# A change to a kernel

A Trainium2 kernel in raw Bass. Each change is traced through the code before it is run; then its result is given, and at the end why.

## The inputs

From the reference program:

~~~python
kernel_name = 'mk_adj_resnorm_d1_adj_r2_5933f7'
_drawn_inputs = setup_inputs
def setup_inputs(seed: int=0):
    np.random.seed(seed)
    _w = jnp.asarray
    def _rec_inputs():
        import jax
        import jax.numpy as jnp
        _gk = jax.random.key(seed)
        x = -0.0001538 + 1 * jax.random.normal(jax.random.fold_in(_gk, 1), (8, 1024, 384), jnp.float32)
        _a = jax.random.bernoulli(jax.random.fold_in(_gk, 2), 0.0078125, (8, 1024, 1024))
        _a = jnp.logical_or(_a, jnp.eye(1024, dtype=bool))
        adj = _a
        return (x, adj)
    x, adj = _rec_inputs()
    def _L0_gnn_setup():
        import jax, jax.numpy as jnp
        import numpy as np
        B, S, H = (4, 1024, 384)
        NUM_HEADS = 6
        HEAD_SIZE = H // NUM_HEADS
        NEG = -9000000000000000.0
        def _heads(x):
            b, s, _ = x.shape
            return x.reshape(b, s, NUM_HEADS, HEAD_SIZE).transpose(0, 2, 1, 3)
        key = jax.random.key(seed)
        ks = jax.random.split(key, 10)
        seq_inputs = jax.random.normal(ks[0], (B, S, H), dtype=jnp.float32)
        gm = jax.random.randint(ks[1], (B, S, S), 0, 2) > 0
        graph_mask = gm | jnp.eye(S, dtype=bool)[None]
        sc = 1.0 / np.sqrt(H)
        Wq = jax.random.normal(ks[2], (H, H), dtype=jnp.float32) * sc
        bq = jnp.zeros((H,), dtype=jnp.float32)
        Wk = jax.random.normal(ks[3], (H, H), dtype=jnp.float32) * sc
        bk = jnp.zeros((H,), dtype=jnp.float32)
        Wv = jax.random.normal(ks[4], (H, H), dtype=jnp.float32) * sc
        bv = jnp.zeros((H,), dtype=jnp.float32)
        Wf = jax.random.normal(ks[5], (H, H), dtype=jnp.float32) * sc
        bf = jnp.zeros((H,), dtype=jnp.float32)
        return {'seq_inputs': seq_inputs, 'Wq': Wq, 'bq': bq, 'Wk': Wk, 'bk': bk, 'Wv': Wv, 'bv': bv, 'Wf': Wf, 'bf': bf, 'graph_mask': graph_mask}
    _L0_gnn_all = _L0_gnn_setup()
    _L0_gnn_in = {k: v for k, v in _L0_gnn_all.items() if k in ('Wq', 'bq', 'Wk', 'bk', 'Wv', 'bv', 'Wf', 'bf')}
    del _L0_gnn_all
    return {'x': x, 'adj': adj, 'L0_gnn_Wq': _L0_gnn_in['Wq'], 'L0_gnn_bq': _L0_gnn_in['bq'], 'L0_gnn_Wk': _L0_gnn_in['Wk'], 'L0_gnn_bk': _L0_gnn_in['bk'], 'L0_gnn_Wv': _L0_gnn_in['Wv'], 'L0_gnn_bv': _L0_gnn_in['bv'], 'L0_gnn_Wf': _L0_gnn_in['Wf'], 'L0_gnn_bf': _L0_gnn_in['bf']}
def setup_inputs(seed=0):
    import zlib
    import numpy as np
    out = dict(_drawn_inputs(seed))
    spreads = {'L0_gnn_bq': (0.0, 0.1),
     'L0_gnn_bk': (0.0, 0.1),
     'L0_gnn_bv': (0.0, 0.1),
     'L0_gnn_bf': (0.0, 0.1)}
    factors = {}
    for name, (base, spread) in spreads.items():
        noise = np.random.default_rng([zlib.crc32(name.encode()), seed]).standard_normal(out[name].shape)
        drawn = base * np.exp(spread * noise) if base else spread * noise
        out[name] = jnp.asarray(drawn.astype(out[name].dtype))
    for name, factor in factors.items():
        out[name] = (out[name] * factor).astype(out[name].dtype)
    return out
~~~

## The kernel

This version passes the check below. Parts that the changes do not touch are left out, as marked.

~~~python
from contextlib import ExitStack
import concourse.bass as bass
from concourse import mybir
F32 = mybir.dt.float32
F32R = mybir.dt.float32r
BF16 = mybir.dt.bfloat16
I32 = mybir.dt.int32
U16 = mybir.dt.uint16
U8 = mybir.dt.uint8
ALU = mybir.AluOpType
ACT = mybir.ActivationFunctionType
P = 128
HALF = 512
BIG = 2.0 ** 53
EPS = 1e-5
HUGE = 3.0e38
HEADS = 6
ROOT_MAGIC = 0x5F3759DF
NEWTON_STEPS = 3
ROOT_OPS = 4 * NEWTON_STEPS + 2
STEPS = 48
AHEAD = 11
PARTS = ("before", "first", "loop", "last", "after")
JOBS = ([(25, 1, ("x", 0)), (25, 1, ("x", 1)), (26, 1, ("x", 2)), (26, 1, ("x", 3)),
         (28, 1, ("x", 4)), (28, 1, ("x", 5)), (29, 1, ("x", 6)), (29, 1, ("x", 7)),
         (31, 1, ("k", 0, 0)), (32, 1, ("k", 0, 1)), (35, 1, ("k", 1, 0)), (37, 1, ("k", 1, 1)),
         (12, 0, ("k", 2, 0)), (15, 0, ("k", 2, 1)),
         (33, 1, ("q", 0)), (41, 1, ("q", 1)), (1, 0, ("q", 2)), (9, 0, ("q", 3)), (17, 0, ("q", 4)), (24, 0, ("q", 5)),
         (44, 1, ("v", 0)), (45, 1, ("v", 1)), (47, 1, ("v", 2)), (0, 0, ("v", 3)), (2, 0, ("v", 4)),
         (3, 0, ("v", 5)), (4, 0, ("v", 6)), (5, 0, ("v", 7))]
        + [(s, -1, ("p", n)) for n, s in enumerate((7, 8, 10, 11, 16, 19, 20, 21))]
        + [(46, 1, ("n", 0))] + [(8 * blk - 2, 0, ("n", blk)) for blk in range(1, 6)])
EXTRAS = ([(s, -1, ("load res", g)) for g, s in enumerate((1, 1, 12, 15))]
          + [(s, -1, ("residual", g)) for g, s in enumerate((4, 5, 14, 17))]
          + [(s, -1, ("root", g)) for g, s in enumerate((9, 12, 20, 22))]
          + [(s, -1, ("normalise", g)) for g, s in enumerate((10, 13, 21, 23))]
          + [(s, -1, ("store", g)) for g, s in enumerate((10, 13, 21, 23))]
          + [(s, 1, ("load x", g)) for g, s in enumerate((12, 12, 25, 26))]
          + [(s, 1, ("load adj", c)) for c, s in enumerate((27, 32, 35, 41))]
          + [(s, 1, ("mask", n)) for n, s in enumerate((30, 31, 33, 34, 39, 40, 43, 44))]
          + [(39, 1, ("turn adj", 0)), (47, 1, ("turn adj", 1))])
def in_batch(step):
    return step // STEPS, step % STEPS
def slot(s):
    def at(kind, step):
        db, t = in_batch(step)
        return (kind, db, t)
    def block_at(kind, first, *more):
        db, t = in_batch(s - first)
        return [(kind, db, (t // 8,) + more)] if t % 8 == 0 else []
    events = [at("seed", s + 1), ("scores", 0, s), ("exp", 0, s), at("max", s + AHEAD)]
    events += block_at("split", -3)
    events += block_at("sums", 10)
    events += [at("mix", s - 2)]
    events += block_at("raw", 9)
    events += [(job[0], db, job) for where, db, job in JOBS if where == s]
    for chunk in range(4):
        events += block_at("inverse", 11 + chunk, chunk)
    events += block_at("context", 14)
    events += block_at("context parts", 15)
    events += [at("add", s - 1)] if (s - 1) % 8 else []
    events += [(job[0], db, job) for where, db, job in EXTRAS if where == s]
    return events
def part(name):
    kept = {"before": (1,), "first": (0, 1), "loop": (-1, 0, 1), "last": (-1, 0), "after": (-1,)}[name]
    events = [e for s in range(STEPS) for e in slot(s) if e[1] in kept]
    if name == "before":
        for w, ahead_of in ((1, "k"), (0, "q"), (2, "v")):
            at = [e[0] for e in events].index(ahead_of)
            events.insert(at, ("weight", 1, w))
        events.append(("weight", 1, 3))
    return events
MISC = ("x", "k", "q", "v", "p", "n", "sums")
COUNTS = {"misc": MISC, "split job": ("x", "k", "q"), "seed": ("seed",), "scores": ("scores",), "exp": ("exp",),
# ... lines 75 to 79 left out
    def __init__(self, batches):
        self.batches = batches
        self.seen = {}
        parts = [("before", -1), ("first", 0)] + [("loop", b) for b in range(1, batches - 1)]
        for name, b in parts + [("last", batches - 1), ("after", batches)]:
            for kind, db, what in part(name):
                names = [n for n, kinds in COUNTS.items() if kind in kinds]
                if kind in ("load x", "load res", "store", "turn adj"):
                    names.append((kind, what[1] % 2))
                for n in names:
                    numbers = self.seen.setdefault(n, {})
                    numbers[(b + db, kind, what)] = len(numbers) + 1
    def through(self, at, counted, kind, db, what, preset=0):
        reg, b = at
        numbers = self.seen[counted]
        if reg is None:
            return numbers.get((b + db, kind, what), 0) + preset
        counts = [numbers.get((c + b + db, kind, what), 0) + preset for c in range(self.batches - 2)]
        stride = counts[1] - counts[0]
        assert counts == [counts[0] + c * stride for c in range(self.batches - 2)] and counts[0] > 0
        return reg * stride + counts[0]
def graph_attention(nc, x, adj, wq, bq, wk, bk, wv, bv, wf, bf, out):
    BATCH, S, H = x.shape
    FT = H // P
    TT = S // P
    HS = H // HEADS
    assert (S, H, HS, FT) == (1024, 384, 64, 3)
    SCALE = -1.0 / 8.0
# ... lines 108 to 111 left out
    with ExitStack() as ctx:
        def sb(name, shape, dt):
            return ctx.enter_context(nc.sbuf_tensor(name, shape, dt))
        def ps(name, shape):
            return ctx.enter_context(nc.psum_tensor(name, shape, F32))
        def sem(name):
            return ctx.enter_context(nc.semaphore(name))
        weight_hi = sb("weight_hi", [P, 4, FT, H], F32R)
        weight_lo = sb("weight_lo", [P, 4, FT, H], F32R)
        xt_hi = sb("xt_hi", [P, FT, S], F32R)
        xt_lo = sb("xt_lo", [P, FT, S], F32R)
        k_hi = sb("k_hi", [P, 3, S], F32R)
        k_lo = sb("k_lo", [P, 3, S], F32R)
        q_hi = sb("q_hi", [P, 3, HALF], F32R)
        q_lo = sb("q_lo", [P, 3, HALF], F32R)
        v_all = sb("v_all", [P, TT, H], F32)
        max_cols = sb("max_cols", [P, 4, P], F32R)
        max_rows = sb("max_rows", [P, 2, HALF], F32R)
        prob = sb("prob", [P, 4, 2, HALF], F32)
        prob_sum = sb("prob_sum", [P, 2, HALF], F32)
        x_in = sb("x_in", [P, 2, 2, H], F32)
        res = sb("res", [P, 2, 2, H], F32)
        adj_in = sb("adj_in", [P, 2, S], U8)
        mask = sb("mask", [P, TT, S], BF16)
        adj_t = sb("adj_t", [P, 4, S], U16)
        raw = sb("raw", [P, HALF], F32)
        inv_rows = sb("inv_rows", [P, HALF], F32)
        context = sb("context", [P, 2, 3, S], F32R)
        ident = sb("ident", [P, P], F32)
        ident_r = sb("ident_r", [P, P], F32R)
        minus_ones = sb("minus_ones", [P, P], F32R)
        ones = sb("ones", [P, HS], F32)
# ... lines 144 to 147 left out
        bv_rows = sb("bv_rows", [P, H], F32)
# ... lines 149 to 154 left out
        shift = sb("shift", [P, 2, 2], F32)
        score_ps = ps("score_ps", [P, 2, 2, HALF])
        max_ps = ps("max_ps", [P, 2, HALF])
        context_ps = ps("context_ps", [P, HALF])
        misc_ps = ps("misc_ps", [P, HALF])
        context_hi, context_lo = context[:, 0], context[:, 1]
        prob_flat = prob[:].rearrange("p a b c -> p (a b c)")
        res_flat = res[:].rearrange("p a b c -> p (a b c)")
        weight_raw = [flat[:, n * FT * H:(n + 1) * FT * H].rearrange("p (t h) -> p t h", t=FT)
                      for flat, n in ((prob_flat, 0), (prob_flat, 1), (prob_flat, 2), (res_flat, 0))]
        adj_t_bytes = adj_t[:].bitcast(U8).rearrange("p c (q e) -> p c q e", e=2)
        weights_in = [sem(f"weights_in{w}") for w in range(4)]
        qk_biases_in = sem("qk_biases_in")
# ... lines 168 to 170 left out
        weights_done = sem("weights_done")
        bits_set = sem("bits_set")
# ... lines 173 to 194 left out
        job_done = sem("job_done")
        hi_done = sem("hi_done")
        job_out = sem("job_out")
# ... lines 198 to 207 left out
        def through(at, counted, kind, db, what, preset=0):
            return order.through(at, counted, kind, db, what, preset)
        def step_through(at, kind, db, step):
            more, t = in_batch(step)
            return order.through(at, kind, kind, db + more, t)
        def block_through(at, kind, db, blk, *more):
            back, blk = blk // 6, blk % 6
            return order.through(at, kind, kind, db + back, (blk,) + more)
        def misc_before(at, kind, db, what):
            return through(at, "misc", kind, db, what) + (-1)
        def added_through(at, db, step):
            return step_through(at, "add", db, step + 1 if step % 8 == 0 else step)
        def run(engine, body):
            body("before", (None, -1))
            body("first", (None, 0))
            with engine.Fori(0, BATCH - 2) as c:
                body("loop", (c, 1))
            body("last", (None, BATCH - 1))
            body("after", (None, BATCH))
        def batch_index(at, db):
            reg, b = at
            return b + db if reg is None else reg + (b + db)
        block = ctx.enter_context(nc.Block())
        @block.sync
        def _(sp):
            def load_weight(w, src):
                sp.dma_start(weight_raw[w], src.rearrange("(t p) n -> p t n", p=P)).then_inc(weights_in[w], 16)
            def load_rest():
                load_weight(0, wq)
                for n, bias in enumerate((bq, bk)):
                    sp.dma_start(bias_raw[:, n, :], bias.rearrange("(t p) -> p t", p=P),
                                 allow_slow_non_contiguous=True).then_inc(qk_biases_in, 16)
                load_weight(2, wv)
                load_weight(3, wf)
                sp.dma_start(bv_rows[:], bv.partition_broadcast(P)).then_inc(vf_biases_in, 16)
                sp.dma_start(bf_rows[:], bf.partition_broadcast(P)).then_inc(vf_biases_in, 16)
            def body(name, at):
                if name == "first":
                    sp.wait_ge(weights_done, 4)
                for kind, db, what in part(name):
                    if kind == "load x":
                        g = what[1]
                        b = batch_index(at, db)
                        if g >= 2:
                            sp.wait_ge(job_done, through(at, "misc", "x", db, ("x", 2 * g - 3)))
                        else:
                            sp.wait_ge(job_done, through(at, "misc", "x", db - 1, ("x", 2 * g + 5)))
                        sp.sem_inc(sp_waited, 1)
                        sp.dma_start(x_in[:, g % 2], x_pairs[b, :, g]).then_inc(x_loaded[g % 2], 16)
                        if name == "before" and g == 1:
                            load_rest()
                    elif kind == "load res":
                        g = what[1]
                        b = batch_index(at, db)
                        before = (db, ("store", g - 2)) if g >= 2 else (db - 1, ("store", g + 2))
                        sp.wait_ge(stored[g % 2], through(at, ("store", g % 2), "store", *before, preset=1) * 16)
                        sp.sem_inc(sp_waited, 1)
                        sp.dma_start(res[:, g % 2], x_pairs[b, :, g]).then_inc(res_loaded[g % 2], 16)
                    elif kind == "store":
                        g = what[1]
                        b = batch_index(at, db)
                        sp.wait_ge(normalised, through(at, "normalise", kind="normalise", db=db,
                                                       what=("normalise", g)) * 2)
                        sp.sem_inc(sp_waited, 1)
                        sp.dma_start(out_pairs[b, :, g], res[:, g % 2]).then_inc(stored[g % 2], 16)
                    elif kind == "load adj":
                        c = what[1]
                        b = batch_index(at, db)
                        before = (db, ("mask", 2 * c - 1)) if c else (db - 1, ("mask", 7))
                        sp.wait_ge(mask_done, through(at, "mask", "mask", *before))
                        sp.sem_inc(sp_waited, 1)
                        sp.dma_start(adj_in[:], adj_pairs[b, :, c]).then_inc(adj_loaded, 16)
                    elif kind == "turn adj":
                        half = what[1]
                        b = batch_index(at, db)
                        sp.wait_ge(seeded, step_through(at, "seed", db - 1, 39 + 8 * half))
                        sp.sem_inc(sp_waited, 1)
                        for n in range(4 * half, 4 * half + 4):
                            rows = adj_pairs[b, :, n // 2, n % 2].bitcast(U16)
                            sp.dma_start_transpose(adj_t[:, :, n * P:(n + 1) * P], rows).then_inc(adj_turned[half], 16)
# ... lines 288 to 294 left out
        def _(pe):
            def three_products(dst, pieces):
                for t, (left_hi, left_lo, right_hi, right_lo) in enumerate(pieces):
                    pe.matmul(dst, left_hi, right_hi, start=(t == 0), stop=False)
                    pe.matmul(dst, left_hi, right_lo, start=False, stop=False)
                    last = pe.matmul(dst, left_lo, right_hi, start=False, stop=(t == FT - 1))
                return last
            def scores(at, db, t):
                blk, kt = t // 8, t % 8
                pair = blk // 2
                keys = slice(kt * P, (kt + 1) * P)
                pe.wait_ge(seeded, step_through(at, "seed", db, t))
                if kt == 0:
                    more, n = (db, blk)
                    pe.wait_ge(job_out, through(at, "misc", "n", more, ("n", n)))
                rows = [slice(0, 64), slice(64, P)]
                for k_part, q_part in ((k_hi, q_hi), (k_hi, q_lo), (k_lo, q_hi)):
                    for head in range(2):
                        pe.matmul(score_ps[:, t % 2, head], k_part[rows[head], pair, keys],
                                  q_part[rows[head], blk % 3, :], start=False, stop=False, skip_group_check=True)
                for head in range(2):
                    last = pe.matmul(score_ps[:, t % 2, head], minus_ones[rows[head], :],
                                     max_rows[rows[head], blk % 2, :], start=False, stop=True, skip_group_check=True)
                last.then_inc(scores_done, 1)
            def max_scores(at, db, m):
                blk, qt, half = m // 8, m % 8 // 2, m % 2
                pair = blk // 2
                pe.wait_ge(max_done, step_through(at, "max", db, m - 1))
                if m % 8 == 0:
                    pe.wait_ge(job_out, through(at, "misc", "q", db, ("q", blk)))
                for head in range(2):
                    rows = slice(64 * head, 64 * head + 64)
                    last = pe.matmul(max_ps[:, head], q_hi[rows, blk % 3, qt * P:(qt + 1) * P],
                                     k_hi[rows, pair, half * HALF:(half + 1) * HALF], start=True, stop=True)
                last.then_inc(max_scores_done, 1)
            def mix(at, db, u):
                blk, kt = u // 8, u % 8
                pe.wait_ge(exp_done, step_through(at, "exp", db, u))
                if kt == 0:
                    pe.wait_ge(raw_done, block_through(at, "raw", db, blk - 1))
                if blk == 0:
                    pe.wait_ge(job_out, through(at, "misc", "v", db, ("v", kt)))
                for head in range(2):
                    col = (2 * (blk // 2) + head) * HS
                    last = pe.matmul(context_ps[64 * head:64 * head + 64, :], v_all[:, kt, col:col + HS],
                                     prob[:, u % 4, head], start=(kt == 0), stop=(kt == 7))
                last.then_inc(mixed, 1)
            def body(name, at):
                for kind, db, what in part(name):
                    if kind == "weight" and what == 1:
                        pe.wait_ge(weights_done, 1)
                        ramp = weight_hi[:, 1].rearrange("p t h -> p (t h)")[:, 0:HALF]
                        for step in range(2):
                            for head in range(2):
                                pe.matmul(score_ps[:, step, head], weight_hi[:, 1, 0, 0:P], ramp, start=True,
                                          stop=True).then_inc(bits_set, 1)
                    elif kind == "weight":
                        pe.wait_ge(weights_done, through(at, "weight", "weight", db, what))
                    elif kind == "scores":
                        scores(at, db, what)
                    elif kind == "max":
                        max_scores(at, db, what)
                    elif kind == "mix":
                        mix(at, db, what)
                    elif kind in MISC:
                        pe.wait_ge(job_out, misc_before(at, kind, db, what))
                    if kind == "sums":
                        blk = what[0]
                        pe.wait_ge(added, step_through(at, "add", db, 8 * blk + 7))
                        for head in range(2):
                            last = pe.matmul(misc_ps[64 * head:64 * head + 64, :], ones[:], prob_sum[:, head],
                                             start=True, stop=True)
                        last.then_inc(job_done, 1)
                    elif kind == "n":
                        blk = what[1]
                        pe.wait_ge(low_split, block_through(at, "split", db, blk))
                        for qt in range(4):
                            last = pe.matmul(misc_ps[:, qt * P:(qt + 1) * P], max_cols[:, qt, :], ident_r[:],
                                             start=True, stop=True)
                        last.then_inc(job_done, 1)
                    elif kind == "x":
                        n = what[1]
                        pe.wait_ge(x_loaded[n // 2 % 2],
                                   through(at, ("load x", n // 2 % 2), "load x", db, ("load x", n // 2)) * 16)
                        for t in range(FT):
                            last = pe.transpose(misc_ps[:, t * P:(t + 1) * P],
                                                x_in[:, n // 2 % 2, n % 2, t * P:(t + 1) * P], ident[:])
                        last.then_inc(job_done, 1)
                    elif kind in ("k", "q"):
                        w, pair, piece = (1, what[1], what[2]) if kind == "k" else (0, what[1] // 2, what[1] % 2)
                        feat = slice(pair * P, (pair + 1) * P)
                        tok = slice(piece * HALF, (piece + 1) * HALF)
                        three_products(misc_ps[:], [
                            (weight_hi[:, w, t, feat], weight_lo[:, w, t, feat], xt_hi[:, t, tok], xt_lo[:, t, tok])
                            for t in range(FT)]).then_inc(job_done, 1)
                    elif kind == "v":
                        tok = slice(what[1] * P, (what[1] + 1) * P)
                        three_products(misc_ps[:, 0:H], [
                            (xt_hi[:, t, tok], xt_lo[:, t, tok], weight_hi[:, 2, t, :], weight_lo[:, 2, t, :])
                            for t in range(FT)]).then_inc(job_done, 1)
                    elif kind == "p":
                        n = what[1]
                        if n % 4 == 0:
                            pe.wait_ge(context_lo_done, block_through(at, "context parts", db, 4 + n // 4))
                        tok = slice(n * P, (n + 1) * P)
                        three_products(misc_ps[:, 0:H], [
                            (context_hi[:, t, tok], context_lo[:, t, tok], weight_hi[:, 3, t, :],
                             weight_lo[:, 3, t, :]) for t in range(FT)]).then_inc(job_done, 1)
            pe.wait_ge(consts_done, 3)
            run(pe, body)
        @block.scalar
        def _(act):
            def body(name, at):
                if name == "first":
                    act.wait_ge(weights_done, 4)
                for kind, db, what in part(name):
                    if kind == "weight":
                        act.wait_ge(weights_in[what], 16)
                        nc.scalar.activation(weight_hi[:, what], weight_raw[what], ACT.Copy,
                                             scale=SCALE if what == 0 else 1.0).then_inc(weights_hi_done, 1)
                        if what == 1:
                            act.wait_ge(bias_scaled, 2)
                    elif kind == "seed":
# ... lines 418 to 420 left out
                        if name == "before" and t == 0:
                            act.wait_ge(bits_set, 4)
                        if t % 8 == 0 and blk < 2:
                            act.wait_ge(adj_turned[half], through(at, ("turn adj", half), "turn adj", db,
                                                                  ("turn adj", half)) * 64)
                        act.wait_ge(exp_done, step_through(at, "exp", db, t - 2))
                        rows = adj_t_bytes[:, kt // 2, half * HALF:(half + 1) * HALF, kt % 2]
                        nc.scalar.activation(score_ps[:, t % 2], rows.unsqueeze(1).to_broadcast([P, 2, HALF]),
                                             ACT.Identity, scale=-BIG, bias=big[:]).then_inc(seeded, 1)
                    elif kind == "exp":
                        t = what
                        act.wait_ge(scores_done, step_through(at, "scores", db, t))
                        act.wait_ge(mixed, step_through(at, "mix", db, t - 4))
                        act.wait_ge(added, added_through(at, db, t - 4))
                        nc.scalar.activation(prob[:, t % 4], score_ps[:, t % 2], ACT.Exp,
                                             scale=-1.0).then_inc(exp_done, 1)
                    elif kind == "raw":
                        blk = what[0]
                        act.wait_ge(mixed, step_through(at, "mix", db, 8 * blk + 7))
                        act.wait_ge(context_lo_done, block_through(at, "context parts", db, blk - 1))
                        nc.scalar.activation(raw[:], context_ps[:], ACT.Copy).then_inc(raw_done, 1)
                    elif kind == "sums":
                        blk = what[0]
                        act.wait_ge(job_done, through(at, "misc", kind, db, what))
                        act.wait_ge(context_done, block_through(at, "context", db, blk - 1))
                        nc.scalar.activation(inv_rows[:], misc_ps[:], ACT.Copy).then_inc(job_out, 1)
                    elif kind == "n":
                        blk = what[1]
                        act.wait_ge(job_done, through(at, "misc", kind, db, what))
                        nc.scalar.activation(max_rows[:, blk % 2], misc_ps[:], ACT.Copy).then_inc(job_out, 1)
                    elif kind == "x":
                        n = what[1]
                        act.wait_ge(job_done, through(at, "misc", kind, db, what))
                        src = misc_ps[:, 0:H].rearrange("p (t q) -> p t q", t=FT)
                        nc.scalar.activation(xt_hi[:, :, n * P:(n + 1) * P], src, ACT.Copy).then_inc(hi_done, 1)
                    elif kind in ("k", "q"):
                        act.wait_ge(job_done, through(at, "misc", kind, db, what))
                        if kind == "k":
                            dst, bias = k_hi[:, what[1], what[2] * HALF:(what[2] + 1) * HALF], bias_qk[:, 1, what[1]:what[1] + 1]
                        else:
                            dst, bias = q_hi[:, what[1] % 3], bias_qk[:, 0, what[1] // 2:what[1] // 2 + 1]
                        nc.scalar.activation(dst, misc_ps[:], ACT.Identity, bias=bias).then_inc(hi_done, 1)
                    elif kind == "context parts":
                        blk = what[0]
                        pair, half = blk // 2, blk % 2
                        act.wait_ge(context_done, block_through(at, "context", db, blk))
                        if pair == 0:
                            act.wait_ge(job_done, through(at, "misc", "p", db - 1, ("p", 4 * half + 3)))
                        nc.scalar.activation(context_hi[:, pair, half * HALF:(half + 1) * HALF], raw[:],
                                             ACT.Copy).then_inc(context_hi_done, 1)
                    elif kind == "normalise":
                        g = what[1]
                        act.wait_ge(root_ops, through(at, "root", "root", db, ("root", g)) * ROOT_OPS)
                        for tile in range(2):
                            nc.scalar.activation(res[:, g % 2, tile], res[:, g % 2, tile], ACT.Identity,
                                                 scale=inv_dev[:, g % 2, tile:tile + 1],
                                                 bias=shift[:, g % 2, tile:tile + 1]).then_inc(normalised, 1)
            act.wait_ge(consts_done, 3)
            run(act, body)
        @block.vector
        def _(dve):
            def split_job(at, kind, db, what, dst, hi, src, bias):
                dve.wait_ge(hi_done, through(at, "split job", kind, db, what))
                if bias is None:
                    nc.vector.tensor_tensor(dst, src, hi, ALU.subtract).then_inc(job_out, 1)
                else:
                    nc.vector.scalar_tensor_tensor(out=dst, in0=src, scalar=bias, in1=hi, op0=ALU.add,
                                                   op1=ALU.subtract).then_inc(job_out, 1)
            def body(name, at):
                for kind, db, what in part(name):
                    if kind == "weight":
                        dve.wait_ge(weights_hi_done, through(at, "weight", kind, db, what))
                        nc.vector.scalar_tensor_tensor(out=weight_lo[:, what], in0=weight_raw[what],
                                                       scalar=SCALE if what == 0 else 1.0, in1=weight_hi[:, what],
                                                       op0=ALU.mult, op1=ALU.subtract).then_inc(weights_done, 1)
                    elif kind == "max":
                        m = what
                        blk, qt, half = m // 8, m % 8 // 2, m % 2
                        tile = 4 * (blk % 2) + qt
                        if blk < 2 and half == 0:
                            dve.wait_ge(mask_done, through(at, "mask", "mask", db, ("mask", tile)))
                        dve.wait_ge(max_scores_done, step_through(at, "max", db, m))
                        if half:
                            dve.wait_ge(max_done, step_through(at, "max", db, m - 1))
                        dve.sem_inc(dve_waited, 1)
                        for head in range(2):
                            so_far = low_halves[:, blk % 2, 0, qt, head:head + 1] if half else HUGE
                            last = nc.vector.tensor_tensor_reduce(
                                max_ps[:, head], max_ps[:, head], mask[:, tile, half * HALF:(half + 1) * HALF], 1.0,
                                so_far, ALU.add, ALU.min, low_halves[:, blk % 2, half, qt, head:head + 1])
                        last.then_inc(max_done, 1)
                    elif kind == "x":
                        n = what[1]
                        tok = slice(n * P, (n + 1) * P)
                        src = misc_ps[:, 0:H].rearrange("p (t q) -> p t q", t=FT)
                        split_job(at, kind, db, what, xt_lo[:, :, tok], xt_hi[:, :, tok], src, None)
                    elif kind == "k":
                        pair, piece = what[1:]
                        cols = slice(piece * HALF, (piece + 1) * HALF)
                        split_job(at, kind, db, what, k_lo[:, pair, cols], k_hi[:, pair, cols], misc_ps[:],
                                  bias_qk[:, 1, pair:pair + 1])
                    elif kind == "q":
                        blk = what[1]
                        split_job(at, kind, db, what, q_lo[:, blk % 3], q_hi[:, blk % 3], misc_ps[:],
                                  bias_qk[:, 0, blk // 2:blk // 2 + 1])
                    elif kind == "p":
                        n = what[1]
                        g, tile = n // 2, n % 2
                        rows = res[:, g % 2, tile]
                        done = through(at, "p", kind, db, what)
                        dve.wait_ge(job_done, through(at, "misc", kind, db, what))
                        dve.wait_ge(res_done, through(at, "residual", "residual", db, ("residual", g)))
                        nc.vector.tensor_tensor(rows, misc_ps[:, 0:H], rows, ALU.add).then_inc(job_out, 1)
                        dve.wait_ge(job_out, through(at, "misc", kind, db, what))
                        nc.vector.bn_stats(stats[:, tile, :], rows).then_inc(stats_done, 1)
                        dve.wait_ge(stats_done, done)
                        dve.sem_inc(dve_waited, 1)
                        nc.vector.bn_aggr(mean_var[:, g % 2, tile, :], stats[:, tile, :]).then_inc(mean_done, 1)
                        if tile == 1:
                            pairs_done = through(at, "root", "root", db, ("root", g))
                            dve.wait_ge(mean_done, done)
                            nc.vector.tensor_scalar(var_eps[:, g % 2], mean_var[:, g % 2, :, 1], EPS, None,
                                                    ALU.add).then_inc(var_done, 1)
                            dve.wait_ge(var_done, pairs_done)
                            nc.vector.tensor_scalar(inv_dev[:, g % 2].bitcast(I32), var_eps[:, g % 2].bitcast(I32), -0.5,
                                                    float(ROOT_MAGIC), ALU.mult, ALU.add).then_inc(guess_done, 1)
                    elif kind == "inverse":
                        blk, chunk = what
                        cols = slice(chunk * P, (chunk + 1) * P)
                        if chunk == 0:
                            dve.wait_ge(job_out, through(at, "misc", "sums", db, (blk,)))
                        nc.vector.reciprocal(inv_rows[:, cols], inv_rows[:, cols]).then_inc(inverted, 1)
                    elif kind == "v":
                        dve.wait_ge(job_done, through(at, "misc", kind, db, what))
                        nc.vector.tensor_tensor(v_all[:, what[1]], misc_ps[:, 0:H], bv_rows[:],
                                                ALU.add).then_inc(job_out, 1)
            dve.wait_ge(qk_biases_in, 32)
            nc.vector.tensor_scalar(bias_qk[:, 0, :], bias_raw[:, 0, :], SCALE, None, ALU.mult).then_inc(bias_scaled, 1)
            nc.vector.tensor_copy(bias_qk[:, 1, :], bias_raw[:, 1, :]).then_inc(bias_scaled, 1)
            dve.wait_ge(bias_scaled, 2)
            dve.wait_ge(vf_biases_in, 32)
            run(dve, body)
        @block.gpsimd
        def _(pool):
            def body(name, at):
                for kind, db, what in part(name):
                    if kind == "add":
                        t = what
                        blk = t // 8
                        pool.wait_ge(exp_done, step_through(at, "exp", db, t))
                        if t % 8 == 1:
                            pool.wait_ge(job_done, through(at, "misc", "sums", db + (blk - 1) // 6, ((blk - 1) % 6,)))
                            left = prob[:, (t - 1) % 4]
                        else:
                            pool.wait_ge(added, step_through(at, "add", db, t - 1))
                            left = prob_sum[:]
                        nc.gpsimd.tensor_tensor(prob_sum[:], left, prob[:, t % 4], ALU.add).then_inc(added, 1)
                    elif kind == "mask":
                        n = what[1]
                        pool.wait_ge(adj_loaded, through(at, "load adj", "load adj", db, ("load adj", n // 2)) * 16)
                        pool.wait_ge(max_done, step_through(at, "max", db - 1, 32 + 8 * (n // 4) + 2 * (n % 4) + 1))
                        pool.sem_inc(pool_waited, 1)
                        nc.gpsimd.tensor_scalar(
# ... lines 584 to 650 left out
_INS = ["x", "adj", "L0_gnn_Wq", "L0_gnn_bq", "L0_gnn_Wk", "L0_gnn_bk", "L0_gnn_Wv", "L0_gnn_bv", "L0_gnn_Wf",
        "L0_gnn_bf"]
def kernel(**inputs):
# ... lines 654 to 658 left out
    for name in _INS:
        a = _np.ascontiguousarray(inputs[name])
        arrays[f"in_{name}_dram"] = a
        args.append(nc.dram_tensor(f"in_{name}_dram", a.shape, mybir.dt.from_np(a.dtype), kind="ExternalInput").ap())
    out = nc.dram_tensor("out_0_dram", inputs["x"].shape, F32, kind="ExternalOutput").ap()
# ... lines 664 to 666 left out
~~~

## The check

Each version is built for the chip and then run in the instruction-level simulator with its race detector on. The run must end, and the outputs must be finite and agree with the reference within bounds. A version can fail by a data race, a semaphore race, a deadlock, NaN or inf, wrong values, a read of memory that it has not written, or a refusal by the build. The simulator fills memory that was never written with NaN and refuses most reads of bytes that still belong to an earlier tile. The race detector takes semaphore waits and drains, with what follows from them, as order. Queue order serves between TensorE's matmuls and transposes, except in the row-tile case below; on another engine it does not order a compute instruction's write after an earlier compute instruction's read, whatever the distance. It also counts as data races, when nothing orders them, two engines on one PSUM bank and 32-partition quadrant, reads included; two matmuls from different row tiles of one tiling mode into one bank and quadrant; and two Pool instructions in which different Q7 cores both read or both write the same 16 partitions, the cores being counted from each operand's start partition. A wait on an engine's compute instruction covers its earlier compute instructions. Most reads of SBUF or PSUM bytes last written under another tensor's name are refused, padding included.

## Change 1, to the kernel above

~~~diff
--- before.py
+++ after.py
@@ -19,51 +19,56 @@
 NEWTON_STEPS = 3
 ROOT_OPS = 4 * NEWTON_STEPS + 2
 STEPS = 48
-AHEAD = 11
+SLOTS = 24
+AHEAD = 12
 PARTS = ("before", "first", "loop", "last", "after")
-JOBS = ([(25, 1, ("x", 0)), (25, 1, ("x", 1)), (26, 1, ("x", 2)), (26, 1, ("x", 3)),
-         (28, 1, ("x", 4)), (28, 1, ("x", 5)), (29, 1, ("x", 6)), (29, 1, ("x", 7)),
-         (31, 1, ("k", 0, 0)), (32, 1, ("k", 0, 1)), (35, 1, ("k", 1, 0)), (37, 1, ("k", 1, 1)),
-         (12, 0, ("k", 2, 0)), (15, 0, ("k", 2, 1)),
-         (33, 1, ("q", 0)), (41, 1, ("q", 1)), (1, 0, ("q", 2)), (9, 0, ("q", 3)), (17, 0, ("q", 4)), (24, 0, ("q", 5)),
-         (44, 1, ("v", 0)), (45, 1, ("v", 1)), (47, 1, ("v", 2)), (0, 0, ("v", 3)), (2, 0, ("v", 4)),
-         (3, 0, ("v", 5)), (4, 0, ("v", 6)), (5, 0, ("v", 7))]
-        + [(s, -1, ("p", n)) for n, s in enumerate((7, 8, 10, 11, 16, 19, 20, 21))]
-        + [(46, 1, ("n", 0))] + [(8 * blk - 2, 0, ("n", blk)) for blk in range(1, 6)])
-EXTRAS = ([(s, -1, ("load res", g)) for g, s in enumerate((1, 1, 12, 15))]
-          + [(s, -1, ("residual", g)) for g, s in enumerate((4, 5, 14, 17))]
-          + [(s, -1, ("root", g)) for g, s in enumerate((9, 12, 20, 22))]
-          + [(s, -1, ("normalise", g)) for g, s in enumerate((10, 13, 21, 23))]
-          + [(s, -1, ("store", g)) for g, s in enumerate((10, 13, 21, 23))]
-          + [(s, 1, ("load x", g)) for g, s in enumerate((12, 12, 25, 26))]
-          + [(s, 1, ("load adj", c)) for c, s in enumerate((27, 32, 35, 41))]
-          + [(s, 1, ("mask", n)) for n, s in enumerate((30, 31, 33, 34, 39, 40, 43, 44))]
-          + [(39, 1, ("turn adj", 0)), (47, 1, ("turn adj", 1))])
+EARLY = {0: [(0, ("q", 2))], 2: [(0, ("v", 6))], 3: [(0, ("n", 1))], 4: [(0, ("q", 3))], 6: [(-1, ("p", 3))],
+         7: [(0, ("n", 2))], 8: [(0, ("q", 4))], 11: [(0, ("n", 3))], 12: [(1, ("x", 0))],
+         14: [(1, ("x", 4))], 15: [(0, ("n", 4))], 16: [(1, ("k", 0, 1))], 18: [(1, ("k", 1, 1))],
+         19: [(0, ("n", 5))], 20: [(1, ("q", 1))], 22: [(1, ("v", 1))], 23: [(1, ("n", 0))]}
+LATE = {0: [(0, ("v", 4))], 1: [(0, ("v", 5))], 2: [(-1, ("p", 0))], 3: [(0, ("v", 7))], 4: [(-1, ("p", 1))],
+        5: [(-1, ("p", 2))], 6: [(0, ("k", 2, 0))], 7: [(0, ("k", 2, 1))], 8: [(-1, ("p", 4))], 9: [(-1, ("p", 5))],
+        10: [(-1, ("p", 6))], 11: [(-1, ("p", 7)), (0, ("q", 5))], 12: [(1, ("x", 1)), (1, ("x", 2))],
+        13: [(1, ("x", 3))], 14: [(1, ("x", 5)), (1, ("k", 0, 0))], 15: [(1, ("x", 6)), (1, ("x", 7))],
+        16: [(1, ("q", 0))], 17: [(1, ("k", 1, 0))], 21: [(1, ("v", 0))], 22: [(1, ("v", 2))], 23: [(1, ("v", 3))]}
+EXTRAS = ([(s, -1, ("load res", g)) for g, s in enumerate((0, 0, 7, 9))]
+          + [(s, -1, ("residual", g)) for g, s in enumerate((1, 2, 8, 10))]
+          + [(s, -1, ("root", g)) for g, s in enumerate((5, 7, 10, 12))]
+          + [(s, -1, ("normalise", g)) for g, s in enumerate((6, 8, 11, 13))]
+          + [(s, -1, ("store", g)) for g, s in enumerate((6, 8, 11, 13))]
+          + [(s, 1, ("load x", g)) for g, s in enumerate((6, 6, 12, 13))]
+          + [(s, 1, ("load adj", c)) for c, s in enumerate((10, 13, 16, 19))]
+          + [(s, 1, ("mask", n)) for n, s in enumerate((11, 12, 14, 15, 17, 18, 20, 21))]
+          + [(19, 1, ("turn adj", 0)), (23, 1, ("turn adj", 1))])
 def in_batch(step):
     return step // STEPS, step % STEPS
 def slot(s):
+    t = 2 * s
     def at(kind, step):
         db, t = in_batch(step)
         return (kind, db, t)
     def block_at(kind, first, *more):
-        db, t = in_batch(s - first)
-        return [(kind, db, (t // 8,) + more)] if t % 8 == 0 else []
-    events = [at("seed", s + 1), ("scores", 0, s), ("exp", 0, s), at("max", s + AHEAD)]
-    events += block_at("split", -3)
-    events += block_at("sums", 10)
-    events += [at("mix", s - 2)]
-    events += block_at("raw", 9)
-    events += [(job[0], db, job) for where, db, job in JOBS if where == s]
+        db, n = (s - first) // SLOTS, (s - first) % SLOTS
+        return [(kind, db, (n // 4,) + more)] if n % 4 == 0 else []
+    def jobs(table):
+        return [(job[0], db, job) for db, job in table.get(s, [])]
+    events = [at("max", t + AHEAD), ("scores", 0, t), ("scores", 0, t + 1), at("max", t + 1 + AHEAD)]
+    events += [("exp", 0, t), at("seed", t + 2)]
+    events += block_at("sums", 5)
+    events += [("exp", 0, t + 1)] + jobs(EARLY) + [at("seed", t + 3), at("mix", t - 2), at("mix", t - 1)]
+    events += block_at("raw", 4)
+    events += jobs(LATE)
+    events += block_at("split", -2)
     for chunk in range(4):
-        events += block_at("inverse", 11 + chunk, chunk)
-    events += block_at("context", 14)
-    events += block_at("context parts", 15)
-    events += [at("add", s - 1)] if (s - 1) % 8 else []
+        events += block_at("inverse", 6 + chunk // 2, chunk)
+    events += [at("add", u) for u in (t - 2, t - 1) if u % 8]
+    events += block_at("context", 7)
+    events += block_at("context parts", 8)
     events += [(job[0], db, job) for where, db, job in EXTRAS if where == s]
     return events
 def part(name):
     kept = {"before": (1,), "first": (0, 1), "loop": (-1, 0, 1), "last": (-1, 0), "after": (-1,)}[name]
-    events = [e for s in range(STEPS) for e in slot(s) if e[1] in kept]
+    events = [e for s in range(SLOTS) for e in slot(s) if e[1] in kept]
     if name == "before":
         for w, ahead_of in ((1, "k"), (0, "q"), (2, "v")):
             at = [e[0] for e in events].index(ahead_of)
@@ -158,6 +163,7 @@
         context_ps = ps("context_ps", [P, HALF])
         misc_ps = ps("misc_ps", [P, HALF])
         context_hi, context_lo = context[:, 0], context[:, 1]
+        spare_ps = [misc_ps[:], context_ps[:], score_ps[:, 1, 0], score_ps[:, 1, 1]]
         prob_flat = prob[:].rearrange("p a b c -> p (a b c)")
         res_flat = res[:].rearrange("p a b c -> p (a b c)")
         weight_raw = [flat[:, n * FT * H:(n + 1) * FT * H].rearrange("p (t h) -> p t h", t=FT)
@@ -213,8 +219,16 @@
         def block_through(at, kind, db, blk, *more):
             back, blk = blk // 6, blk % 6
             return order.through(at, kind, kind, db + back, (blk,) + more)
-        def misc_before(at, kind, db, what):
-            return through(at, "misc", kind, db, what) + (-1)
+        def spread_jobs(name, at, kind, db, what):
+            return name == "before" and (kind != "v" or what[1] < 3) and kind != "n"
+        def job_bank(name, at, kind, db, what):
+            if spread_jobs(name, at, kind, db, what):
+                return spare_ps[(through(at, "misc", kind, db, what) - 1) % 4]
+            return misc_ps[:]
+        def bank_free(name, at, kind, db, what):
+            back = 4 if spread_jobs(name, at, kind, db, what) else 1
+            count = through(at, "misc", kind, db, what)
+            return max(count - back, 0) if name == "before" else count + (-back)
         def added_through(at, db, step):
             return step_through(at, "add", db, step + 1 if step % 8 == 0 else step)
         def run(engine, body):
@@ -341,14 +355,7 @@
                 last.then_inc(mixed, 1)
             def body(name, at):
                 for kind, db, what in part(name):
-                    if kind == "weight" and what == 1:
-                        pe.wait_ge(weights_done, 1)
-                        ramp = weight_hi[:, 1].rearrange("p t h -> p (t h)")[:, 0:HALF]
-                        for step in range(2):
-                            for head in range(2):
-                                pe.matmul(score_ps[:, step, head], weight_hi[:, 1, 0, 0:P], ramp, start=True,
-                                          stop=True).then_inc(bits_set, 1)
-                    elif kind == "weight":
+                    if kind == "weight":
                         pe.wait_ge(weights_done, through(at, "weight", "weight", db, what))
                     elif kind == "scores":
                         scores(at, db, what)
@@ -357,19 +364,26 @@
                     elif kind == "mix":
                         mix(at, db, what)
                     elif kind in MISC:
-                        pe.wait_ge(job_out, misc_before(at, kind, db, what))
+                        pe.wait_ge(job_out, bank_free(name, at, kind, db, what))
+                        bank = job_bank(name, at, kind, db, what)
                     if kind == "sums":
                         blk = what[0]
                         pe.wait_ge(added, step_through(at, "add", db, 8 * blk + 7))
                         for head in range(2):
-                            last = pe.matmul(misc_ps[64 * head:64 * head + 64, :], ones[:], prob_sum[:, head],
+                            last = pe.matmul(bank[64 * head:64 * head + 64, :], ones[:], prob_sum[:, head],
                                              start=True, stop=True)
                         last.then_inc(job_done, 1)
                     elif kind == "n":
                         blk = what[1]
+                        if name == "before":
+                            ramp = weight_hi[:, 1].rearrange("p t h -> p (t h)")[:, 0:HALF]
+                            for step in range(2):
+                                for head in range(2):
+                                    pe.matmul(score_ps[:, step, head], weight_hi[:, 1, 0, 0:P], ramp, start=True,
+                                              stop=True).then_inc(bits_set, 1)
                         pe.wait_ge(low_split, block_through(at, "split", db, blk))
                         for qt in range(4):
-                            last = pe.matmul(misc_ps[:, qt * P:(qt + 1) * P], max_cols[:, qt, :], ident_r[:],
+                            last = pe.matmul(bank[:, qt * P:(qt + 1) * P], max_cols[:, qt, :], ident_r[:],
                                              start=True, stop=True)
                         last.then_inc(job_done, 1)
                     elif kind == "x":
@@ -377,19 +391,19 @@
                         pe.wait_ge(x_loaded[n // 2 % 2],
                                    through(at, ("load x", n // 2 % 2), "load x", db, ("load x", n // 2)) * 16)
                         for t in range(FT):
-                            last = pe.transpose(misc_ps[:, t * P:(t + 1) * P],
+                            last = pe.transpose(bank[:, t * P:(t + 1) * P],
                                                 x_in[:, n // 2 % 2, n % 2, t * P:(t + 1) * P], ident[:])
                         last.then_inc(job_done, 1)
                     elif kind in ("k", "q"):
                         w, pair, piece = (1, what[1], what[2]) if kind == "k" else (0, what[1] // 2, what[1] % 2)
                         feat = slice(pair * P, (pair + 1) * P)
                         tok = slice(piece * HALF, (piece + 1) * HALF)
-                        three_products(misc_ps[:], [
+                        three_products(bank, [
                             (weight_hi[:, w, t, feat], weight_lo[:, w, t, feat], xt_hi[:, t, tok], xt_lo[:, t, tok])
                             for t in range(FT)]).then_inc(job_done, 1)
                     elif kind == "v":
                         tok = slice(what[1] * P, (what[1] + 1) * P)
-                        three_products(misc_ps[:, 0:H], [
+                        three_products(bank[:, 0:H], [
                             (xt_hi[:, t, tok], xt_lo[:, t, tok], weight_hi[:, 2, t, :], weight_lo[:, 2, t, :])
                             for t in range(FT)]).then_inc(job_done, 1)
                     elif kind == "p":
@@ -397,7 +411,7 @@
                         if n % 4 == 0:
                             pe.wait_ge(context_lo_done, block_through(at, "context parts", db, 4 + n // 4))
                         tok = slice(n * P, (n + 1) * P)
-                        three_products(misc_ps[:, 0:H], [
+                        three_products(bank[:, 0:H], [
                             (context_hi[:, t, tok], context_lo[:, t, tok], weight_hi[:, 3, t, :],
                              weight_lo[:, 3, t, :]) for t in range(FT)]).then_inc(job_done, 1)
             pe.wait_ge(consts_done, 3)
@@ -451,7 +465,7 @@
                     elif kind == "x":
                         n = what[1]
                         act.wait_ge(job_done, through(at, "misc", kind, db, what))
-                        src = misc_ps[:, 0:H].rearrange("p (t q) -> p t q", t=FT)
+                        src = job_bank(name, at, kind, db, what)[:, 0:H].rearrange("p (t q) -> p t q", t=FT)
                         nc.scalar.activation(xt_hi[:, :, n * P:(n + 1) * P], src, ACT.Copy).then_inc(hi_done, 1)
                     elif kind in ("k", "q"):
                         act.wait_ge(job_done, through(at, "misc", kind, db, what))
@@ -459,7 +473,8 @@
                             dst, bias = k_hi[:, what[1], what[2] * HALF:(what[2] + 1) * HALF], bias_qk[:, 1, what[1]:what[1] + 1]
                         else:
                             dst, bias = q_hi[:, what[1] % 3], bias_qk[:, 0, what[1] // 2:what[1] // 2 + 1]
-                        nc.scalar.activation(dst, misc_ps[:], ACT.Identity, bias=bias).then_inc(hi_done, 1)
+                        nc.scalar.activation(dst, job_bank(name, at, kind, db, what), ACT.Identity,
+                                             bias=bias).then_inc(hi_done, 1)
                     elif kind == "context parts":
                         blk = what[0]
                         pair, half = blk // 2, blk % 2
@@ -512,16 +527,16 @@
                     elif kind == "x":
                         n = what[1]
                         tok = slice(n * P, (n + 1) * P)
-                        src = misc_ps[:, 0:H].rearrange("p (t q) -> p t q", t=FT)
+                        src = job_bank(name, at, kind, db, what)[:, 0:H].rearrange("p (t q) -> p t q", t=FT)
                         split_job(at, kind, db, what, xt_lo[:, :, tok], xt_hi[:, :, tok], src, None)
                     elif kind == "k":
                         pair, piece = what[1:]
                         cols = slice(piece * HALF, (piece + 1) * HALF)
-                        split_job(at, kind, db, what, k_lo[:, pair, cols], k_hi[:, pair, cols], misc_ps[:],
+                        split_job(at, kind, db, what, k_lo[:, pair, cols], k_hi[:, pair, cols], job_bank(name, at, kind, db, what),
                                   bias_qk[:, 1, pair:pair + 1])
                     elif kind == "q":
                         blk = what[1]
-                        split_job(at, kind, db, what, q_lo[:, blk % 3], q_hi[:, blk % 3], misc_ps[:],
+                        split_job(at, kind, db, what, q_lo[:, blk % 3], q_hi[:, blk % 3], job_bank(name, at, kind, db, what),
                                   bias_qk[:, 0, blk // 2:blk // 2 + 1])
                     elif kind == "p":
                         n = what[1]
@@ -552,8 +567,8 @@
                         nc.vector.reciprocal(inv_rows[:, cols], inv_rows[:, cols]).then_inc(inverted, 1)
                     elif kind == "v":
                         dve.wait_ge(job_done, through(at, "misc", kind, db, what))
-                        nc.vector.tensor_tensor(v_all[:, what[1]], misc_ps[:, 0:H], bv_rows[:],
-                                                ALU.add).then_inc(job_out, 1)
+                        nc.vector.tensor_tensor(v_all[:, what[1]], job_bank(name, at, kind, db, what)[:, 0:H],
+                                                bv_rows[:], ALU.add).then_inc(job_out, 1)
             dve.wait_ge(qk_biases_in, 32)
             nc.vector.tensor_scalar(bias_qk[:, 0, :], bias_raw[:, 0, :], SCALE, None, ALU.mult).then_inc(bias_scaled, 1)
             nc.vector.tensor_copy(bias_qk[:, 1, :], bias_raw[:, 1, :]).then_inc(bias_scaled, 1)
~~~

### Trace

1. The hunks in order.
 - `JOBS` is replaced by `EARLY`/`LATE` over 24 slots of two steps each. `AHEAD` becomes 12 and `EXTRAS` and `slot` are rewritten. This moves events of every kind.
 - `part` loops over 24 slots. The insertion of `("weight", 1, w)` before the first k, q and v stays.
 - `spare_ps` names four PSUM banks: `misc_ps`, `context_ps`, `score_ps[:, 1, 0]`, `score_ps[:, 1, 1]`.
 - `misc_before` becomes `spread_jobs`, `job_bank` and `bank_free`. The wait on `job_out` is now count-4 for jobs x, k, q and v0..v2 of "before", and count-1 otherwise.
 - The ramp matmuls that set bits in `score_ps` move from weight 1 to the "n" event of "before".
 - PE writes `bank`. ACT and DVE read `job_bank(...)` for x, k, q and v.

2. Event list of "before" (db = 1). Slot 12: x0, x1, x2. Slot 13: x3. Slot 14: x4, x5, k(0,0). Slot 15: x6, x7. Slot 16: k(0,1), q0. Slot 17: k(1,0). Slot 18: max 0 and 1 around k(1,1). Slot 20: q1. Slot 21: v0. Slot 22: v1, v2. Slot 23: seed 0, n0, seed 1, v3. Misc numbers: x0..x5 = 1..6, k(0,0) = 7, x6 = 8, x7 = 9, k(0,1) = 10, q0 = 11, k(1,0) = 12, k(1,1) = 13, q1 = 14, v0..v2 = 15..17, n0 = 18, v3 = 19.

3. Are the four banks reused safely? Job 5 uses bank 0 and waits `job_out >= 1`; job 10 uses bank 1 and waits for 6, and job 6 was its last user. DVE increments `job_out` in queue order after its read, and that read comes after `hi_done` from ACT. PE therefore writes a bank only when both readers are done. Each bank is a whole 2 KiB bank, so different jobs share no bank. The banks hold.

4. Is `job_out` a semaphore race with ACT's increments? ACT increments it for "n" and "sums" only. n0 is not spread, so PE waits for 17 before it; v3 waits for 18. Two engines never have increments pending together in "before", and the other parts use count-1. Ordered.

5. Does seed 0 deadlock against the ramp? ACT holds at `act.wait_ge(bits_set, 4)` in slot 23. PE reaches n0 after `job_out >= 17`. Job 17 is v2, which only DVE evacuates, and all ACT work of earlier slots precedes the seed in ACT's queue. PE then fires four ramp matmuls before waiting on `low_split`. No cycle appears in these lines. The ramp reads `weight_hi[:, 1]`, covered by the `weights_done` wait before job 7, and writes the spare score banks after jobs 1..17 are out.

6. The old wait did a second service: with count-1, every earlier job's SBUF output was complete. With count-4, what covers the data a job reads? Take k(0,0), number 7: it reads `xt_hi[:, t, 0:512]` and `xt_lo` for x0..x3, and waits for `job_out >= 3`, which covers x0..x2 only. x3 is number 4. However, weight 1 is inserted right before the first "k", so PE also runs `pe.wait_ge(weights_done, ...)` with count 1. DVE makes that increment in the weight event, queued after the splits of x0..x5. A wait on an engine's compute instruction covers its earlier compute instructions, so x3's `xt_lo` is covered, and through `hi_done` its `xt_hi` as well. This one closes.

7. Take k(0,1), number 10, in slot 16. `tok = slice(512, 1024)`, so it reads `xt_hi` and `xt_lo` written by x4, x5, x6 and x7. `bank_free` gives max(10-4, 0) = 6, so PE waits `job_out >= 6`, meaning x5 is out. x6 is number 8 and x7 number 9. Does another PE wait lie between? Weight 1 stands before k(0,0), ahead of x6 and x7 in DVE's queue. Weight 0 is inserted before the first "q", q0, which is LATE of slot 16, after the EARLY k(0,1). Weight 2 stands before v0. The first "max" in "before" is slot 18 (36 + 12 = 48). The x events make PE wait on `x_loaded` and on counts 4 and 5. `job_done` is PE's own signal and PE never waits on it. None of these covers the ACT `activation(xt_hi[:, :, n * P:(n + 1) * P], ...)` for n = 6, 7, nor the DVE write of `xt_lo` for those tiles.

8. Timing of that gap. After x7's transposes PE needs only count 6. ACT must first wait for job 8, copy x6, wait for job 9 and copy x7; DVE follows with the splits. k(0,1)'s first matmul reads `xt_hi[:, 0, 512:1024]`, including columns 896..1023 that x7 writes, directly after x7's transposes. The read and the writes have no order on any schedule, and the read probably comes before the write. In this first batch those columns of `xt_hi` have never been written, so NaN may be read too; the unordered access is the underlying fact.

9. Other jobs. q0 (tokens 0..511) has weight 0's wait, queued on DVE after k(0,1). k(1,0), number 12, waits for 8 and reads x0..x3: covered. k(1,1), number 13, waits for 9, so x7 is covered. q1 waits for 10. v0..v2 wait for 11..13 and read x0..x2. max 0 waits for q0's `job_out` count, 11, covering k(0,1). k(0,1) is the one reader left open.

10. The steady schedule, briefly. `q_hi[:, 0]` is rewritten by q3 in slot 4, after block 0's scores in slots 0..3 on PE, and ACT waits for q3's `job_done`. v0 of the next batch comes in LATE of slot 21, after mix 40 of the same slot. v4 in slot 0 follows mix 44 of slot 23. split 1 is in slot 2, n1 is in slot 3 and block 1 starts in slot 4. These hold. In the loop the count-1 wait protects k(0,1).

11. Weighing. The bank rotation is sound, but the looser wait also dropped the data order for k(0,1) in "before", and it is missing on every schedule. The forecast is a race between PE's read of `xt_hi`/`xt_lo` and the x6/x7 writes by ACT and DVE. A report of the never-written or NaN columns is the second possibility, since it has the same cause.

Verdict before the run: it fails with a data race (chance of passing: 4 in 100).

### Result

The version failed with a data race.

~~~text
RaceCondition: Single-core race (core 0)
WRITE(xt_hi) without proper synchronization with prior op READ(xt_hi) which is PE instruction #34, but this WRITE is only synchronized with PE instructions through #30.
Prior Instruction I-409 :  PE Matmult wait:S[job_out]>=6 out=[dt.float32@context_ps_set:[[512, 128], [1, 512]]] in=[dt.float32r@xt_hi_set+512:[[3072, 128], [1, 512]], dt.float32r@weight_hi_set+1152:[[4608, 128], [1, 128]]] start_tensor_calc=True stop_tensor_calc=False tile_size=(128, 128) tile_position=(0, 0) 
Current Instruction I-3945 : ACT Activation wait:S[job_done]>=8 out=[dt.float32r@xt_hi_set+768:[[3072, 128], [1024, 3], [1, 128]]] in=[dt.float32@score_ps_set+1536:[[2048, 128], [1, 384]], 0, 1, 0] func=ActivationFunctionType.Copy  update:S[hi_done]++1
~~~

## Trying a fix

Step 7 found it: the READ is k(0,1)'s matmul after `job_out` >= 6, the WRITE ACT's x6 copy after `job_done` >= 8. PE must wait for x7's count, 9. Separately, raw(1) precedes context parts(0), whose `context_lo_done` it awaits, in slot 8; parts move to slot 7.

~~~diff
--- before.py
+++ after.py
@@ -64,5 +64,5 @@
     events += [at("add", u) for u in (t - 2, t - 1) if u % 8]
     events += block_at("context", 7)
-    events += block_at("context parts", 8)
+    events += block_at("context parts", 7)
     events += [(job[0], db, job) for where, db, job in EXTRAS if where == s]
     return events
@@ -399,4 +399,6 @@
                         feat = slice(pair * P, (pair + 1) * P)
                         tok = slice(piece * HALF, (piece + 1) * HALF)
+                        if name == "before":
+                            pe.wait_ge(job_out, through(at, "misc", "x", db, ("x", 4 * piece + 3)))
                         three_products(bank, [
                             (weight_hi[:, w, t, feat], weight_lo[:, w, t, feat], xt_hi[:, t, tok], xt_lo[:, t, tok])
~~~

Count 9 covers x7's split on DVE and, through `hi_done`, ACT's copies, while the four banks still rotate. The race hid a likely deadlock: ACT met raw(1) before context parts(0). At slot 7 the parts follow context(0) and precede raw(1), and parts(1) at slot 11 still follows p7. The writer of `context_lo` is not printed, so its waits remain the main risk, along with any other order in the new schedule. Chance of passing: 80 in 100.

The patched version passed the check.

The run confirms the two hunks together, in the simulator only; the patched version was not run on a chip. The added wait cures the reported fault and keeps the four-bank rotation; only k(0,1) is held longer by it, so its overlap with the last x splits goes. A larger count for that job in `bank_free` would also serve. No run tested the "context parts" move alone, and the deadlock behind it assumes a left-out producer of `context_lo_done`.

## Why change 1 failed

The deciding rule is that a wait which frees a PSUM bank does not by itself make a job's SBUF inputs ready. Before the change, `misc_before` (count - 1) made every earlier split finish, which protected `xt_hi` and `xt_lo` as well as the bank.

The Trainium skill's architecture overview states the underlying rule for the chip too: engines run in parallel and only semaphores order them. PE could multiply unwritten columns, so a chip run could give wrong values; none is shown.

For the second, likely fault the rule is queue order. An engine that waits for a count which depends on its own later instruction never reaches that instruction. ACT's `raw` for block 1 must therefore come after its "context parts" for block 0.

The trace in hindsight. Steps 6 and 7 decided it: they compare what the lowered count covers with what each job reads, and find weight 1's wait rescuing k(0,0) but nothing rescuing k(0,1). The message settles step 8's doubt: the unordered access is what is reported. Step 2 is wrong on one order: in slot 18 both max 0 and max 1 come before k(1,1), not around it, since `slot` lists both ahead of `jobs(EARLY)`. Step 3's "different jobs share no bank" holds only for jobs in flight together, as jobs four apart use the same bank. Step 5 calls the ramp's targets the spare score banks, but the ramp writes all four score banks, of which only the two of `score_ps[:, 1]` are spare. None of these slips changes the forecast.

The trace's step 10 did not compare "context parts" with `raw`, which share slot 8. The order there is likely a deadlock, not seen in a run, since the `context_lo_done` producer is left out. The patched version puts "context parts" one slot earlier and passes.

To carry over. When jobs rotate over several PSUM banks and the wait is lowered to the bank's last user, list for each job the SBUF inputs that the old, higher count also covered, and find a wait that still covers each.
